# A change to a kernel

A Trainium2 kernel in raw Bass. Each change is traced through the code before it is run; then its result is given, and at the end why.

## The inputs

From the reference program:

~~~python
kernel_name = 'mk_adj_resnorm_d2_adj_256_531f40'
~~~

The reference program's inputs, by name, type and shape:

~~~text
x: float32 [8, 2048, 256]
adj: int32 [8, 2048, 2048]
L0_gnn_W: float32 [512, 256]
L0_gnn_b: float32 [256]
L1_gnn_W: float32 [256, 256]
L1_gnn_a1: float32 [32]
L1_gnn_a2: float32 [32]
L1_gnn_edge_emb: float32 [50, 8]
L1_gnn_ln_gamma: float32 [256]
L1_gnn_ln_beta: float32 [256]
~~~

## The kernel

This version passes the check below. Parts that the changes do not touch are left out, as marked.

~~~python
import numpy as np
import concourse.bass as bass
from concourse import mybir
from contextlib import ExitStack
F32 = mybir.dt.float32
BF16 = mybir.dt.bfloat16
I32 = mybir.dt.int32
ALU = mybir.AluOpType
ACT = mybir.ActivationFunctionType
AX = mybir.AxisListType.X
P = 128
B, N, C = 8, 2048, 256
H, DH = 8, 32
T = N // P
TOP = 25
PART = 13
LIST = 32
CH = N // 16
CAND = 16 * 8
ROW = C + H
MARK = 4096.0
FAR = -1.0e30
# ... lines 23 to 34 stand in the diff
    _at = RING_AT[-1] + SLOTS[len(RING_AT) - 1] if RING_AT else 0
    RING_AT.append(_at if _at + _k <= RING else 0)
RING_AT += [RING - SLOTS[-1] - SLOTS[-2], RING - SLOTS[-1]]
def _overlap(u, w):
    return RING_AT[u] < RING_AT[w] + SLOTS[w] and RING_AT[w] < RING_AT[u] + SLOTS[u]
BACK = [min(d for d in range(1, 5) if d == 4 or _overlap(u, (u - d) % T)) for u in range(T)]
SORT_AT = 12
LATE_AT = 4
def build(nc, x, adj, w0, b0, w1, a1, a2, emb, gamma, beta, out):
    ctx = ExitStack()
    with ctx:
# ... lines 46 to 51 left out
        def dram(name, width):
            return nc.dram_tensor(name, (B * N, width), F32).ap()
        agg_d = dram("agg_d", C)
        x1_d = dram("x1_d", C)
        table_d = dram("table_d", ROW)
        first_d = nc.dram_tensor("first_d", (N, ROW), F32).ap()
        att_d = dram("att_d", C)
# ... lines 59 to 61 left out
        adj_i = [sb(f"adj_i{q}", [P, N], I32) for q in range(2)]
        adj_h2 = sb("adj_h2", [P, 2 * N], BF16)
        adj_h = [adj_h2[:, N * q:N * (q + 1)] for q in range(2)]
# ... lines 65 to 72 left out
        wide = sb("wide", [P, T * ROW])
        moved = sb("moved", [P, T * LIST])
        fill = sb("fill", [P, T * LIST])
# ... lines 76 to 88 left out
        ring = sb("ring", [P, RING * ROW])
# ... lines 90 to 102 left out
        tab = [sb(f"tab{q}", [P, ROW]) for q in range(2)]
# ... lines 104 to 113 left out
        w1_s = sb("w1_s", [P, 2, ROW + H])
        b0_s = sb("b0_s", [1, C])
        b1_s = sb("b1_s", [1, ROW + H])
        a1_s = sb("a1_s", [P, DH])
        a2_s = sb("a2_s", [P, DH])
# ... lines 119 to 121 left out
        mark_h = sb("mark_h", [P, P], BF16)
        ones_h = sb("ones_h", [64, P], BF16)
        value_row = sb("value_row", [P, N])
        cols_h = sb("cols_h", [64, N], BF16)
# ... lines 126 to 140 left out
        cols_i = wide[:, N:2 * N].bitcast(I32)
        all_g = wide[:, 0:PART * C]
        mask = adj_i[1][:, :].bitcast(F32)
        heat = adj_h2[:, :].bitcast(F32)
        graph_tab = wide[:, :]
        heat_t = adj_i[0][:, :].bitcast(F32)
        score_p = [pb(f"score_p{h}", [P, N // 2]) for h in range(2)]
# ... lines 148 to 153 left out
        weights_ld = sem("weights_ld")
        consts_done = sem("consts_done")
        weights_done = sem("weights_done")
# ... lines 157 to 216 left out
        def need(eng, s, value):
            if not isinstance(value, int) or value > 0:
                eng.wait_ge(s, value)
        def hold(eng, s, value):
            if not isinstance(value, int):
                eng.wait_ge(s, value)
                eng.sem_inc(passed, 1)
            elif value > 0:
                eng.wait_ge(s, value)
        half, hl = T // 2, T // 2 * LIST
        def landed(eng, dma_sem, count, to):
            eng.wait_ge(dma_sem, count)
            eng.sem_clear(dma_sem)
            eng.sem_inc(to, 1)
        def tile_at(u, width):
            return ring[:, RING_AT[u] * ROW:RING_AT[u] * ROW + SLOTS[u] * width]
        def gathered(order_b, u):
            return 16 * (order_b * sum(SLOTS[u % 4::4]) + sum(SLOTS[u % 4:u + 1:4]))
        def two_back(n, t):
            return n - 1 if t else n
# ... lines 237 to 247 stand in the diff
            stage2(B - 1, True, True)
            stage2(B, False, True)
        block = ctx.enter_context(nc.Block())
        @block.sync
        def _(sp):
            sp.dma_start(w0_s[:, :, :], w0.rearrange("(c p) n -> p c n", p=P)).then_inc(weights_ld, 16)
            sp.dma_start(w1_s[:, :, 0:C], w1.rearrange("(c p) n -> p c n", p=P)).then_inc(weights_ld, 16)
            sp.dma_start(b0_s[:, :], b0.rearrange("(a n) -> a n", a=1)).then_inc(weights_ld, 16)
            sp.dma_start(a1_s[:, :], a1.rearrange("(a n) -> a n", a=1).broadcast_to([P, DH])).then_inc(weights_ld, 16)
            sp.dma_start(a2_s[:, :], a2.rearrange("(a n) -> a n", a=1).broadcast_to([P, DH])).then_inc(weights_ld, 16)
            sp.dma_start(gam[:, :], gamma.rearrange("(a n) -> a n", a=1).broadcast_to([P, C])).then_inc(weights_ld, 16)
            sp.dma_start(bet[:, :], beta.rearrange("(a n) -> a n", a=1).broadcast_to([P, C])).then_inc(weights_ld, 16)
            sp.wait_ge(consts_done, 1)
            sp.dma_start(b1_s[:, ROW:ROW + H], emb[1:2, :]).then_inc(weights_ld, 16)
            def load_adj(b, t):
                n, q = b * T + t, t % 2
                need(sp, cast_done, n - 1)
                sp.dma_start(adj_i[q][:, :], adj_rows[tile_rows(b, t), :]).then_inc(adj_ld[q], 16)
            def search_again(b):
                hold(sp, flag_ready, 2 * b + 1)
                over = sp.value_load(flag_i[0:1, bass.ds(2 * b, 1)])
                with sp.If(over > 0):
                    with sp.Fori(0, T) as t:
                        sp.wait_ge(again_used, b * T + t)
                        sp.dma_start(adj_i[0][:, :], adj_rows[bass.ds(b * N + t * P, P), :])\
# ... lines 273 to 277 left out
            def load_pair(b, t):
                n, q = b * T + t, t % 2
                if t == 0:
                    hold(sp, graph_out, b + 1)
                need(sp, x1_ready, two_back(n, t))
                sp.dma_start(pair[q][:, 0:C], x_rows[tile_rows(b, t), :]).then_inc(pair_ld[q], 16)
                sp.dma_start(pair[q][:, C:2 * C], agg_d[tile_rows(b, t), :]).then_inc(pair_ld[q], 16)
            def store_table(b, t):
                n, q = b * T + t, t % 2
                sp.wait_ge(tab_ready, n + 1)
                sp.dma_start(x1_d[tile_rows(b, t), :], x1[q][:, :]).then_inc(tab_out[q], 16)
                sp.dma_start(table_d[tile_rows(b, t), :], tab[q][:, :]).then_inc(tab_out[q], 16)
                if t == T - 1:
# ... lines 291 to 301 stand in the diff
                        if not t_f:
                            load_pair(b - 1, 0)
                        if t_f < T - 1:
                            load_pair(b - 1, t_f + 1)
# ... lines 306 to 317 stand in the diff
                hold(sp, flag_ready, 2 * b + 2)
                many = sp.value_load(flag_i[0:1, bass.ds(2 * b + 1, 1)])
                with sp.If(many > 0):
                    sp.dma_start(graph_tab.rearrange("p (t c) -> p t c", c=ROW),
                                 table_d[bass.ds(b * N, N), :].rearrange("(t p) c -> p t c", p=P))\
                        .then_inc(dense_dma, 16)
                    landed(sp, dense_dma, 16, dense_tab)
                    with sp.Fori(0, T) as t:
                        sp.wait_ge(dense_mask, b * T + t)
                        sp.dma_start(adj_i[0][:, :], adj_rows[bass.ds(b * N + t * P, P), :])\
# ... lines 328 to 330 left out
                        sp.dma_start(att_d[bass.ds(b * N + t * P, P), :], all_res[:, :])\
# ... lines 332 to 337 left out
            def load_pair2(b, t):
# ... lines 339 to 342 left out
                sp.dma_start(pair[q][:, 0:C], att_d[tile_rows(b, t), :]).then_inc(pair_ld[q], 16)
# ... lines 344 to 348 left out
            def stage2(b, reduce, finish):
                t_f = 0
                for u in range(T):
                    for _ in range(FINISH[u] if finish else 0):
# ... lines 353 to 360 left out
                if finish:
                    store_final(b - 1, T - 1)
            program(sp, stage1, bridge, stage2)
            for q in range(2):
                sp.wait_ge(final_out[q], 16 * B * T // 2)
        @block.gpsimd
        def _(pool):
            steps = 0
            def step(last):
                nonlocal steps
                steps += 1
# ... lines 372 to 399 stand in the diff
            assert steps == CONSTS
            redone = pool.alloc_register("redone")
            pool.reg_mov(redone, 0)
            def gather(b, u, table, width, order_b):
                n, before = order_b * T + u, order_b * T + u - BACK[u] + 1
                if table is x_rows:
                    hold(pool, rows_used0, before)
                elif isinstance(order_b, int) and order_b == B and u < BACK[u]:
                    pool.wait_ge(rows_used0, before)
                else:
                    hold(pool, rows_used, before - B * T)
                for k in range(SLOTS[u]):
                    at = u * LIST + k
                    pool.indirect_dma_start(
                        out=tile_at(u, width)[:, k * width:(k + 1) * width], out_offset=None, in_=table,
                        in_offset=bass.IndirectOffsetOnAxis(ap=idx_cur[:, at:at + 1], axis=0),
                        bounds_check=B * N - 1, oob_is_err=False).then_inc(rows_ld[u % 4], 16)
            def scatter(order_b, u, to):
                n, q = order_b * T + u, u % 2
                hold(pool, res_ready, n + 1)
                pool.indirect_dma_start(
                    out=to, out_offset=bass.IndirectOffsetOnAxis(ap=own_cur[:, u:u + 1], axis=0),
                    in_=res[q][:, :], in_offset=None, bounds_check=B * N - 1,
                    oob_is_err=False).then_inc(res_out[q], 16)
            def redo(b):
                hold(pool, flag_ready, 2 * b + 2)
                many = pool.value_load(flag_i[0:1, bass.ds(2 * b + 1, 1)])
                with pool.If(many > 0):
                    for q in range(2):
                        hold(pool, res_out[q], 16 * half * (b + 1))
                    with pool.Fori(0, T) as u:
                        for part, slots in enumerate((range(PART), range(PART, TOP))):
                            hold(pool, redo_idx, 2 * (b * T + u) + part + 1)
                            for i, k in enumerate(slots):
                                pool.indirect_dma_start(
                                    out=all_g[:, i * C:(i + 1) * C], out_offset=None, in_=x_rows,
                                    in_offset=bass.IndirectOffsetOnAxis(ap=all_idx[:, k:k + 1], axis=0),
                                    bounds_check=B * N - 1, oob_is_err=False).then_inc(redo_dma, 16)
# ... lines 438 to 441 left out
                        pool.indirect_dma_start(
                            out=agg_d, out_offset=bass.IndirectOffsetOnAxis(ap=all_own[:, :], axis=0),
                            in_=all_res[:, :], in_offset=None, bounds_check=B * N - 1,
                            oob_is_err=False).then_inc(redo_dma, 16)
                        pool.reg_add(redone, redone, 16)
                        pool.wait_ge(redo_dma, redone)
                        pool.sem_inc(redo_out, 1)
                with pool.Else():
                    pool.sem_inc(redo_ld, 2 * T)
                    pool.sem_inc(redo_out, T)
            def end_graph(order_b):
# ... lines 453 to 459 stand in the diff
                    if u == T // 2:
# ... lines 461 to 475 stand in the diff
                for u in range(1, T):
# ... lines 477 to 483 stand in the diff
                        hold(pool, early_ready, B + b + 1)
                        pool.wait_ge(table_ready, B)
                    if u == T // 2:
# ... lines 487 to 497 stand in the diff
        @block.scalar
        def _(act):
            def cast(b, t):
                n, q = b * T + t, t % 2
                act.wait_ge(adj_ld[q], 16 * (b * (T // 2) + t // 2 + 1))
                need(act, score_ready, 2 * n - 2)
                act.activation(adj_h[q], adj_i[q][:, :], ACT.Copy,
                               accum_out=degree[:, bass.ds(n, 1)]).then_inc(cast_done, 1)
            def finish_a(b, t):
                n = b * T + t
# ... lines 508 to 510 left out
            def finish_b(b, t):
# ... lines 512 to 518 left out
                act.activation(tab[q][:, :], wh_p[:, 0:ROW], ACT.Copy)
                act.activation(self_s[:, bass.ds(n * H, H)], wh_p[:, ROW:ROW + H], ACT.Copy)\
                    .then_inc(tab_ready, 1)
                if t == T - 1:
                    act.wait_ge(summed, n + 1)
                    act.activation(mean_wh[:, bass.ds(b * C, C)], sum_p[:, 0:C], ACT.Copy,
                                   scale=1.0 / N).then_inc(mean_ready, 1)
            def finish(b, t):
                finish_a(b, t)
                if t:
                    finish_b(b, t - 1)
                act.wait_ge(var_ready, b * T + t + 1)
# ... lines 531 to 544 stand in the diff
                    for _ in range(FINISH[u]):
                        finish(B - 1, t_f)
                        t_f += 1
                    exps(0, u)
            def exps(b, u):
                n, w = b * T + u, SLOTS[u] * H
                act.wait_ge(logits_ready, n + 1)
                act.activation(pr[:, 0:w], e[:, 0:w], ACT.Exp).then_inc(exp_ready, 1)
            def elu(b, t):
                n = b * T + t
                act.wait_ge(norm_ready, n + 1)
                act.activation(neg[:, :], z[:, :], ACT.Relu, scale=-1.0)
                act.drain()
# ... lines 558 to 561 left out
            def dense(b):
# ... lines 563 to 565 left out
                with act.If(many > 0):
                    with act.Fori(0, T) as t:
                        with act.Fori(0, H) as h:
# ... lines 569 to 581 left out
            def stage2(b, reduce, finish):
                t_f = 0
                dense(b - 1)
                for u in range(T):
                    if FINISH[u] and not t_f:
                        root(b - 1, 0)
                    if reduce:
                        exps(b, u)
                    for _ in range(FINISH[u]):
                        elu(b - 1, t_f)
                        t_f += 1
                        root(b - 1, t_f)
# ... lines 594 to 602 stand in the diff
                for h in range(2):
                    need(pe, score_used, 2 * n + h - 1)
                    for c in range(2):
                        o = score_p[h][:, 512 * c:512 * (c + 1)]
                        at = slice(1024 * h + 512 * c, 1024 * h + 512 * (c + 1))
                        pe.matmul(o, mark_h[:, :], adj_h[q][:, at], start=True, stop=False)
                        last = pe.matmul(o, ones_h[:, :], cols_h[:, at], start=False, stop=True)
                    last.then_inc(score_ready, 1)
            def sum_flag(k, col):
                pe.wait_ge(flag_put, k)
# ... lines 613 to 630 left out
            def finish_b(b, t):
# ... lines 632 to 639 left out
                pe.matmul(wh_p[:, 0:ROW + H], ones[0:1, :], b1_s[0:1, :], start=True, stop=False)
                for c in range(2):
                    last = pe.matmul(wh_p[:, 0:ROW + H], x1_t[:, P * c:P * (c + 1)], w1_s[:, c, :],
# ... lines 643 to 649 left out
            def finish(b, t):
                finish_a(b, t)
                if t:
                    finish_b(b, t - 1)
                if t == T - 1:
                    finish_b(b, t)
            def attend(b, u):
                n, q = (B + b) * T + u, u % 2
                pe.wait_ge(rows_weighted, b * T + u + 1)
                need(pe, res_ready, n - 1)
                for k in range(SLOTS[u]):
# ... lines 661 to 677 stand in the diff
                    for _ in range(FINISH[u]):
                        finish(B - 1, t_f)
                        t_f += 1
                    attend(0, u)
            def dense(b):
                hold(pe, dense_out, T * b)
                pe.wait_ge(flag_ready, 2 * b + 2)
                many = pe.value_load(flag_i[0:1, bass.ds(2 * b + 1, 1)])
                with pe.If(many > 0):
                    hold(pe, dense_tab, b + 1)
                    with pe.Fori(0, T) as t:
                        for h in range(H):
                            m = (b * T + t) * H + h
                            pe.wait_ge(dense_e, m)
                            for c in range(T):
                                last = pe.matmul(
                                    score_p[c // 8][:, P * (c % 8):P * (c % 8 + 1)],
                                    graph_tab[:, c * ROW + C + h:c * ROW + C + h + 1].broadcast_to([P, P]),
# ... lines 696 to 706 left out
                            for c in range(T):
                                last = pe.matmul(sum_p[:, h * DH:(h + 1) * DH],
                                                 heat_t[:, P * c:P * (c + 1)],
                                                 graph_tab[:, c * ROW + h * DH:c * ROW + (h + 1) * DH],
# ... lines 711 to 714 left out
                    pe.sem_inc(dense_turn, 4 * T * H)
                    pe.sem_inc(dense_att, T * H)
            def stage2(b, reduce, finish_):
                dense(b - 1)
                for u in range(T if reduce else 0):
                    attend(b, u)
            program(pe, stage1, bridge, stage2)
        @block.vector
        def _(dve):
            v = nc.vector
# ... lines 725 to 743 stand in the diff
                    settle()
                    if r < 3:
                        v.match_replace(src, put(r), src, 0.0)
                        settle()
            def search(b, t):
                n = b * T + t
                settle()
                for h in range(2):
                    hold(dve, score_ready, 2 * n + h + 1)
                    for c in range(8):
                        at = 8 * (8 * h + c)
                        last = v.max(cand[:, at:at + 8], score_p[h][:, CH * c:CH * (c + 1)])
                    last.then_inc(score_used, 1)
                settle()
                v.tensor_reduce(eighth[:, t:t + 1],
                                cand[:, :].rearrange("p (c k) -> p c k", k=8)[:, :, 7], AX, ALU.max)
                settle()
                top_lists(cand[:, :], lambda r: lists[:, t * LIST + 8 * r:t * LIST + 8 * r + 8])
            def search_again(b):
                settle()
                v.tensor_reduce(flag_in[:, 1:2], eighth[:, :], AX, ALU.max)
                settle()
                v.tensor_scalar(flag_in[:, 0:1], flag_in[:, 1:2], MARK, None, ALU.is_gt)\
# ... lines 767 to 772 left out
                with dve.If(over > 0):
                    with dve.Fori(0, T) as t:
                        dve.wait_ge(again_ld, b * T + t + 1)
                        v.tensor_tensor(wide[:, 0:N], adj_i[0][:, :], value_row[:, :], ALU.mult)\
                            .then_inc(again_used, 1)
                        settle()
                        top_lists(wide[:, 0:N], lambda r: top[:, 8 * r:8 * r + 8])
# ... lines 780 to 784 left out
            def sort(b):
                at, cur = bass.ds(b * T, T), bass.ds(b * T * LIST, T * LIST)
                v.scalar_tensor_tensor(key[:, :], degree[:, at], float(T), rev[:, :],
                                       ALU.mult, ALU.add)
# ... lines 789 to 796 left out
                v.tensor_tensor(pick, order[:, :].unsqueeze(2).broadcast_to([P, T, T]),
                                key[:, :].unsqueeze(1).broadcast_to([P, T, T]), ALU.is_equal)
                settle()
                for i in range(2):
                    prod = wide[:, 0:hl * T].rearrange("p (u k t) -> p u k t", k=LIST, t=T)
                    v.tensor_tensor(prod, pick[:, half * i:half * (i + 1), :].unsqueeze(2)
                                    .broadcast_to([P, half, LIST, T]),
                                    lists[:, :].rearrange("p (t k) -> p k t", k=LIST).unsqueeze(1)
                                    .broadcast_to([P, half, LIST, T]), ALU.mult)
                    settle()
                    v.tensor_reduce(moved[:, hl * i:hl * (i + 1)],
                                    wide[:, 0:hl * T].rearrange("p (a t) -> p a t", t=T), AX, ALU.add)
                    settle()
                prod2 = small[:, :].rearrange("p (u t) -> p u t", t=T)
                v.tensor_tensor(prod2, pick, tno[:, :].unsqueeze(1).broadcast_to([P, T, T]), ALU.mult)
                settle()
                v.tensor_reduce(tile_of[:, :], prod2, AX, ALU.add)
                settle()
                first = moved[:, :].rearrange("p (u k) -> p u k", k=LIST)[:, :, 0:1]\
                    .broadcast_to([P, T, LIST])
                m3 = moved[:, :].rearrange("p (u k) -> p u k", k=LIST)
                v.scalar_tensor_tensor(fill[:, :].rearrange("p (u k) -> p u k", k=LIST), m3, MARK,
                                       first, ALU.is_le, ALU.mult)
                v.tensor_tensor(order[:, :], order[:, :], tile_of[:, :], ALU.add)
                v.tensor_scalar(own[:, :], tile_of[:, :], float(P), row_p[:, 0:1], ALU.mult, ALU.add)
                settle()
                v.scalar_tensor_tensor(moved[:, :], moved[:, :], MARK, moved[:, :],
                                       ALU.is_gt, ALU.mult)
                v.tensor_scalar(deg_all[:, at], order[:, :], float(T - 1), 1.0 / T,
                                ALU.subtract, ALU.mult)
                v.tensor_scalar(own_all[:, at], own[:, :], base_b[:, bass.ds(b, 1)], None, ALU.add)
                settle()
                v.tensor_tensor(moved[:, :], moved[:, :], fill[:, :], ALU.add)
                v.tensor_scalar(low_all[:, at], deg_all[:, at], float(TOP), LOWEST, ALU.is_gt, ALU.mult)
                v.tensor_scalar(has_all[:, at], deg_all[:, at], 0.5, None, ALU.is_gt)
                v.tensor_scalar(hasnt_all[:, at], deg_all[:, at], 0.5, None, ALU.is_lt)
                v.tensor_tensor(key[:, :], deg_all[:, at], slots_c[:, :], ALU.subtract)
                settle()
                v.tensor_scalar(moved[:, :], moved[:, :], -1.0, MARK + N, ALU.mult, ALU.add)
                v.tensor_reduce(key2[:, 0:1], key[:, :], AX, ALU.max)
                settle()
                v.tensor_scalar(idx_all[:, cur], moved[:, :], float(N - 1), base_b[:, bass.ds(b, 1)],
                                ALU.min, ALU.add)
# ... lines 840 to 859 left out
            def max_tile(b, u):
                n, q, k = b * T + u, u % 2, SLOTS[u]
                settle()
                wait_rows(b, u)
                v.tensor_reduce(y[:, :], tile_at(u, C).rearrange("p (k c) -> p c k", c=C),
                                AX, ALU.max).then_inc(rows_used0, 1)
                hold(dve, res_out[q], 16 * (b * half + u // 2))
                settle()
                v.tensor_scalar(res[q][:, :], y[:, :], low_all[:, bass.ds(n, 1)],
                                has_all[:, bass.ds(n, 1)], ALU.max, ALU.mult).then_inc(res_ready, 1)
            def variance(src, j, last=None):
# ... lines 871 to 874 left out
                return v.tensor_scalar(var[:, j:j + 1], mv[:, 2 * j + 1:2 * j + 2], EPS, None, ALU.add)
            def normal(dst, src, j):
                return v.tensor_scalar(dst, src, mv[:, 2 * j:2 * j + 1], rstd[:, j:j + 1],
                                       ALU.subtract, ALU.mult)
            def finish_a(b, t):
# ... lines 880 to 882 left out
                v.scalar_tensor_tensor(z[:, :], lin_p[:, 0:C], 0.0, pair[q][:, 0:C], ALU.max, ALU.add)
# ... lines 884 to 893 left out
            def redo(b):
# ... lines 895 to 898 left out
                with dve.If(many > 0):
                    with dve.Fori(0, T) as u:
# ... lines 901 to 904 left out
                        v.drain().then_inc(redo_idx, 1)
                        hold(dve, redo_ld, 2 * n + 1)
                        v.tensor_reduce(y[:, :], all_g.rearrange("p (k c) -> p c k", c=C),
                                        AX, ALU.max)
                        v.drain().then_inc(redo_idx, 1)
                        hold(dve, redo_ld, 2 * n + 2)
                        v.tensor_reduce(y2[:, :], all_g[:, 0:(TOP - PART) * C]
                                        .rearrange("p (k c) -> p c k", c=C), AX, ALU.max)
                        settle()
                        v.tensor_tensor(y[:, :], y[:, :], y2[:, :], ALU.max)
                        settle()
                        v.tensor_scalar(all_res[:, :], y[:, :], low_all[:, bass.ds(n, 1)],
                                        has_all[:, bass.ds(n, 1)], ALU.max, ALU.mult)
                        v.drain().then_inc(redo_res, 1)
                with dve.Else():
# ... lines 920 to 943 stand in the diff
                        if i:
                            finish_a(b - 1, t_f)
                        finish_b(b - 1, t_f)
# ... lines 947 to 952 stand in the diff
                pick = picks[:, bass.ds(b * T * T, T * T)].rearrange("p (u t) -> p u t", t=T)
                v.tensor_tensor(prod, pick.unsqueeze(2).broadcast_to([P, T, H, T]),
                                self_s[:, bass.ds(b * T * H, T * H)]
                                .rearrange("p (t h) -> p h t", h=H).unsqueeze(1)
                                .broadcast_to([P, T, H, T]), ALU.mult)
                v.tensor_tensor(far_cur[:, :].rearrange("p (u k) -> p u k", k=LIST),
                                kno[:, :].unsqueeze(1).broadcast_to([P, T, LIST]),
                                deg_all[:, bass.ds(b * T, T)].unsqueeze(2).broadcast_to([P, T, LIST]),
                                ALU.is_ge)
                settle()
                v.tensor_reduce(self_cur[:, :], wide[:, 0:T * H * T].rearrange("p (a t) -> p a t", t=T),
                                AX, ALU.add)
                v.tensor_scalar(far_cur[:, :], far_cur[:, :], FAR, None, ALU.mult)
                settle()
            def weights(b, u, fb, ft):
                q, k = u % 2, SLOTS[u]
                g3 = tile_at(u, ROW).rearrange("p (k c) -> p k c", c=ROW)
# ... lines 970 to 975 left out
                if b is not None:
                    wait_rows(B + b, u)
                    v.tensor_tensor(e3, g3[:, :, C:ROW], self_cur[:, u * H:(u + 1) * H].unsqueeze(1)
                                    .broadcast_to([P, k, H]), ALU.add)
# ... lines 980 to 982 left out
                if b is not None:
                    v.scalar_tensor_tensor(e[:, 0:k * H], e[:, 0:k * H], 0.2, e[:, 0:k * H],
                                           ALU.mult, ALU.max)
# ... lines 986 to 990 left out
                if b is not None:
                    v.tensor_tensor(e3, e3, far_cur[:, u * LIST:u * LIST + k].unsqueeze(2)
                                    .broadcast_to([P, k, H]), ALU.add)
                if item:
                    v.tensor_tensor(z[:, :], z[:, :], gam[:, :], ALU.mult)
                settle()
                if b is not None:
                    v.tensor_reduce(mx[:, :], e3.rearrange("p k h -> p h k"), AX, ALU.max)
                if item:
                    v.tensor_tensor(z[:, :], z[:, :], bet[:, :], ALU.add).then_inc(norm_ready, 1)
                if b is not None:
                    settle()
                    v.tensor_tensor(e3, e3, mx[:, :].unsqueeze(1).broadcast_to([P, k, H]),
                                    ALU.subtract).then_inc(logits_ready, 1)
            def combine(b, u):
# ... lines 1006 to 1008 left out
                v.scalar_tensor_tensor(res[q][:, :], mean_wh[:, bass.ds(b * C, C)],
                                       hasnt_all[:, bass.ds(n, 1)], att_p[q], ALU.mult, ALU.add)\
                    .then_inc(res_ready, 1)
            def attend(b, u, fb, ft):
                item = ft is not None
                if b is not None:
                    n, q, k = b * T + u, u % 2, SLOTS[u]
                    g3 = tile_at(u, ROW).rearrange("p (k c) -> p k c", c=ROW)
# ... lines 1017 to 1020 left out
                    v.tensor_reduce(su[:, :], p3.rearrange("p k h -> p h k"), AX, ALU.add)
# ... lines 1022 to 1024 left out
                if item:
                    hold(dve, elu_ready, fb * T + ft + 1)
                    v.scalar_tensor_tensor(y2[:, :], z[:, :], 0.0, neg[:, :], ALU.max, ALU.add)
                settle()
                if b is not None:
                    v.tensor_scalar(su[:, :], su[:, :], has_all[:, bass.ds(n, 1)], None, ALU.mult)
                if item:
                    v.scalar_tensor_tensor(y2[:, :], y2[:, :], -1.0, pair[ft % 2][:, C:2 * C],
                                           ALU.add, ALU.add).then_inc(pair_used, 1)
                settle()
                if b is not None:
                    v.tensor_tensor(p3, p3, su[:, :].unsqueeze(1).broadcast_to([P, k, H]), ALU.mult)
# ... lines 1037 to 1042 left out
                if b is not None:
                    g4 = g3[:, :, 0:C].rearrange("p k (h d) -> p k h d", d=DH)
                    v.tensor_tensor(g4, g4, p3.unsqueeze(3).broadcast_to([P, k, H, DH]), ALU.mult)\
                        .then_inc(rows_weighted, 1)
                if item:
# ... lines 1048 to 1050 left out
                    for j in range(0 if ft < T - 1 else 1, 2):
                        v.tensor_scalar(var[:, j:j + 1], mv[:, 2 * j + 1:2 * j + 2], EPS, None, ALU.add)
                    v.drain().then_inc(var_ready, 1)
# ... lines 1054 to 1062 left out
            def dense(b):
                hold(dve, dense_out, T * b)
                v.drain().then_inc(dense_go, 1)
                hold(dve, flag_ready, 2 * b + 2)
                many = dve.value_load(flag_i[0:1, bass.ds(2 * b + 1, 1)])
                with dve.If(many > 0):
                    with dve.Fori(0, T) as t:
# ... lines 1070 to 1072 left out
                        v.tensor_scalar(mask, adj_i[0][:, :], -FAR, FAR, ALU.mult, ALU.add)\
                            .then_inc(dense_mask, 1)
                        settle()
                        with dve.Fori(0, H) as h:
# ... lines 1077 to 1079 left out
                            for g in range(2):
                                v.tensor_scalar(heat[:, 1024 * g:1024 * (g + 1)], score_p[g][:, :],
                                                self_s[:, bass.ds(m, 1)], None, ALU.add)
                            settle()
                            v.scalar_tensor_tensor(heat, heat, 0.2, heat, ALU.mult, ALU.max)
                            settle()
                            v.tensor_tensor(heat, heat, mask, ALU.add)
                            settle()
                            v.tensor_reduce(peak[:, :], heat, AX, ALU.max)
                            settle()
                            v.tensor_scalar(peak[:, :], peak[:, :], -1.0, None, ALU.mult)
                            v.drain().then_inc(dense_e, 1)
# ... lines 1092 to 1097 left out
                        v.tensor_scalar(su[:, :], su[:, :], lone[:, 0:1], None, ALU.mult)
                        settle()
                        v.tensor_tensor(y[:, :].rearrange("p (h d) -> p h d", d=DH),
                                        sum_p[:, 0:C].rearrange("p (h d) -> p h d", d=DH),
                                        su[:, :].unsqueeze(2).broadcast_to([P, H, DH]), ALU.mult)
                        settle()
                        v.scalar_tensor_tensor(all_res[:, :], mean_wh[:, bass.ds(b * C, C)],
                                               lone[:, 1:2], y[:, :], ALU.mult, ALU.add)
                        v.drain().then_inc(dense_res, 1)
# ... lines 1107 to 1111 left out
            def bridge():
# ... lines 1113 to 1115 left out
                for u in range(T):
# ... lines 1117 to 1129 left out
                    if u == SORT_AT:
                        early_lists(1, B + 1)
            def stage2(b, reduce, finish):
                t_f = 0
                if reduce:
                    graph_terms(b)
                if isinstance(b, int) and b == B:
# ... lines 1137 to 1140 left out
                rb = b if reduce else None
                for u in range(T):
                    if reduce and u == LATE_AT:
                        late_lists(b, B + b)
                    if FINISH[u] and not t_f:
# ... lines 1146 to 1148 left out
                        v.drain().then_inc(var_ready, 1)
# ... lines 1150 to 1153 left out
                    for _ in range(1, FINISH[u]):
# ... lines 1155 to 1157 left out
                    if reduce and u == SORT_AT and not (isinstance(b, int) and b == B - 1):
                        early_lists(b + 1, B + b + 1)
                last_norm(b - 1)
            program(dve, stage1, bridge, stage2)
_INS = ["x", "adj", "L0_gnn_W", "L0_gnn_b", "L1_gnn_W", "L1_gnn_a1", "L1_gnn_a2",
        "L1_gnn_edge_emb", "L1_gnn_ln_gamma", "L1_gnn_ln_beta"]
def kernel(**inputs):
# ... lines 1165 to 1175 left out
    out = nc.dram_tensor("out_dram", (B, N, C), _mybir.dt.float32, kind="ExternalOutput").ap()
# ... lines 1177 to 1179 left out
~~~

## The check

Each version is built for the chip and then run in the instruction-level simulator with its race detector on. The run must end, and the outputs must be finite and agree with the reference within bounds. A version can fail by a data race, a semaphore race, a deadlock, NaN or inf, wrong values, a read of memory that it has not written, or a refusal by the build. The simulator fills memory that was never written with NaN and refuses most reads of bytes that still belong to an earlier tile.

## Change 1, to the kernel above

~~~diff
--- before.py
+++ after.py
@@ -23,12 +23,16 @@
 LOWEST = -3.0e38
 EPS = 1e-5
 SLOTS = [25, 19, 17, 15, 14, 13, 13, 12, 12, 11, 11, 10, 10, 9, 8, 8]
-SEARCH = [2, 2, 2, 2, 1, 1, 1, 1, 1, 1, 1, 1, 0, 0, 0, 0]
+SEARCH = [3, 2, 2, 1, 1, 1, 1, 1, 1, 1, 1, 1, 0, 0, 0, 0]
 FINISH = [0, 1, 1, 1, 1, 1, 1, 1, 1, 1, 1, 1, 1, 1, 1, 2]
-def ahead(u, lead):
-    done = min(sum(SEARCH[:u]) + lead, T) if u else 0
-    return range(done, min(sum(SEARCH[:u + 1]) + lead, T))
+def ahead(b, u, lead, search, more):
+    begun = 0 if isinstance(b, int) and b == -1 else lead
+    done = min(sum(SEARCH[:u]) + lead, T) if u else begun
+    here = range(done, min(sum(SEARCH[:u + 1]) + lead, T)) if search else []
+    then = range(lead) if more and u == SORT_AT + 1 else []
+    return [(b + 1, t) for t in here] + [(b + 2, t) for t in then]
 CONSTS = 22 + T
+SCORE_CONSTS = 8
 RING = sum(SLOTS[:3])
 RING_AT = []
 for _k in SLOTS[:-2]:
@@ -237,11 +241,12 @@
         def tile_rows(b, t):
             return bass.ds(b * N + t * P, P)
         def program(eng, stage1, bridge, stage2):
-            stage1(-1, True, False, False)
-            stage1(0, True, True, False)
-            with eng.Fori(1, B - 1) as b:
-                stage1(b, True, True, True)
-            stage1(B - 1, False, True, True)
+            stage1(-1, True, False, False, True)
+            stage1(0, True, True, False, True)
+            with eng.Fori(1, B - 2) as b:
+                stage1(b, True, True, True, True)
+            stage1(B - 2, True, True, True, False)
+            stage1(B - 1, False, True, True, False)
             bridge()
             with eng.Fori(1, B - 1) as b:
                 stage2(b, True, True)
@@ -291,11 +296,11 @@
                     for q in range(2):
                         sp.wait_ge(tab_out[q], 16 * T * (b + 1))
                     sp.sem_inc(table_ready, 1)
-            def stage1(b, search, reduce, finish):
+            def stage1(b, search, reduce, finish, more):
                 t_f = 0
                 for u in range(T):
-                    for t in ahead(u, 4) if search else []:
-                        load_adj(b + 1, t)
+                    for at in ahead(b, u, 4, search, more) if u <= SORT_AT else []:
+                        load_adj(*at)
                     if search and u == SORT_AT:
                         search_again(b + 1)
                     for _ in range(FINISH[u] if finish else 0):
@@ -306,12 +311,14 @@
                         if t_f:
                             store_table(b - 1, t_f - 1)
                         t_f += 1
+                    for at in ahead(b, u, 4, search, more) if u > SORT_AT else []:
+                        load_adj(*at)
                 if finish:
                     store_table(b - 1, T - 1)
             def bridge():
                 sp.wait_ge(table_ready, 1)
                 sp.dma_start(first_d, table_d[0:N, :]).then_inc(first_out, 16)
-                stage1(B, False, False, True)
+                stage1(B, False, False, True, False)
             def dense(b):
                 hold(sp, graph_out, B + b + 1)
                 hold(sp, dense_go, b + 1)
@@ -372,28 +379,29 @@
                 last.then_inc(consts_done, 1)
                 pool.wait_ge(consts_done, steps)
             step(pool.memset(b1_s[:, :], 0.0))
+            step(pool.memset(mark_h[:, :], 0.0))
+            step(pool.memset(ones_h[:, :], 1.0))
+            step(pool.memset(cols_i[0:64, :], 0))
+            step(pool.affine_select(out=mark_h[:, :], in_=mark_h[:, :], compare_op=ALU.not_equal,
+                                    fill=MARK, base=0, pattern=[[-1, P]], channel_multiplier=1))
+            step(pool.iota(cols_i[0:1, :], pattern=[[-8, N // 8], [0, 8]], base=N, channel_multiplier=0))
+            step(pool.iota(cols_i[32:33, :], pattern=[[0, N // 8], [-1, 8]], base=0, channel_multiplier=0))
+            step(pool.tensor_copy(cols_h[:, :], cols_i[0:64, :]))
+            assert steps == SCORE_CONSTS
             step(pool.memset(ident[:, :], 0.0))
             step(pool.memset(ones[:, :], 1.0))
-            step(pool.memset(mark_h[:, :], 0.0))
-            step(pool.memset(ones_h[:, :], 1.0))
-            step(pool.memset(cols_i[:, :], 0))
             for u in range(T):
                 step(pool.memset(slots_c[:, u:u + 1], float(SLOTS[u])))
             step(pool.iota(c_i[:, 0:T], pattern=[[1, T]], base=0, channel_multiplier=0))
             step(pool.iota(c_i[:, T:T + LIST], pattern=[[1, LIST]], base=0, channel_multiplier=0))
             step(pool.iota(c_i[:, 48:49], pattern=[[0, 1]], base=0, channel_multiplier=1))
             step(pool.iota(c_i[:, 49:49 + B], pattern=[[N, B]], base=0, channel_multiplier=0))
-            step(pool.iota(cols_i[0:1, :], pattern=[[-8, N // 8], [0, 8]], base=N, channel_multiplier=0))
-            step(pool.iota(cols_i[32:33, :], pattern=[[0, N // 8], [-1, 8]], base=0, channel_multiplier=0))
             step(pool.affine_select(out=ident[:, :], in_=ident[:, :], compare_op=ALU.not_equal,
                                     fill=1.0, base=0, pattern=[[-1, P]], channel_multiplier=1))
-            step(pool.affine_select(out=mark_h[:, :], in_=mark_h[:, :], compare_op=ALU.not_equal,
-                                    fill=MARK, base=0, pattern=[[-1, P]], channel_multiplier=1))
             step(pool.tensor_copy(tno[:, :], c_i[:, 0:T]))
             step(pool.tensor_copy(kno[:, :], c_i[:, T:T + LIST]))
             step(pool.tensor_copy(row_p[:, :], c_i[:, 48:49]))
             step(pool.tensor_copy(base_b[:, :], c_i[:, 49:49 + B]))
-            step(pool.tensor_copy(cols_h[:, :], cols_i[0:64, :]))
             step(pool.iota(cols_i[:, :], pattern=[[-1, N]], base=int(MARK) + N, channel_multiplier=0))
             step(pool.tensor_copy(value_row[:, :], cols_i[:, :]))
             step(pool.tensor_scalar(rev[:, :], tno[:, :], -1.0, float(T - 1), ALU.mult, ALU.add))
@@ -453,7 +461,7 @@
                 for q in range(2):
                     hold(pool, res_out[q], 16 * (T // 2) * (order_b + 1))
                 pool.sem_inc(graph_out, 1)
-            def stage1(b, search, reduce, finish):
+            def stage1(b, search, reduce, finish, more):
                 for u in range(T if reduce else 0):
                     if u == 0:
                         hold(pool, early_ready, b + 1)
@@ -461,15 +469,17 @@
                         hold(pool, late_ready, b + 1)
                     gather(b, u, x_rows, C, b)
                     if u == 0 and finish:
+                        scatter(b - 1, T - 2, agg_d)
                         scatter(b - 1, T - 1, agg_d)
                         redo(b - 1)
                         end_graph(b - 1)
-                    if u:
-                        scatter(b, u - 1, agg_d)
+                    if u > 1:
+                        scatter(b, u - 2, agg_d)
             def bridge():
                 pool.wait_ge(early_ready, B + 1)
                 pool.wait_ge(first_out, 16)
                 gather(0, 0, first_d, ROW, B)
+                scatter(B - 1, T - 2, agg_d)
                 scatter(B - 1, T - 1, agg_d)
                 redo(B - 1)
                 end_graph(B - 1)
@@ -477,7 +487,8 @@
                     if u == T // 2:
                         pool.wait_ge(late_ready, B + 1)
                     gather(0, u, first_d, ROW, B)
-                    scatter(B, u - 1, att_d)
+                    if u > 1:
+                        scatter(B, u - 2, att_d)
             def stage2(b, reduce, finish):
                 for u in range(T if reduce else 0):
                     if u == 0:
@@ -487,11 +498,13 @@
                         hold(pool, late_ready, B + b + 1)
                     gather(b, u, table_d, ROW, B + b)
                     if u == 0 and finish:
+                        scatter(B + b - 1, T - 2, att_d)
                         scatter(B + b - 1, T - 1, att_d)
                         end_graph(B + b - 1)
-                    if u:
-                        scatter(B + b, u - 1, att_d)
+                    if u > 1:
+                        scatter(B + b, u - 2, att_d)
                 if finish and not reduce:
+                    scatter(B + b - 1, T - 2, att_d)
                     scatter(B + b - 1, T - 1, att_d)
                     end_graph(B + b - 1)
             program(pool, stage1, bridge, stage2)
@@ -531,14 +544,14 @@
                 act.activation(std[:, 0:1], var[:, 0:1], ACT.Sqrt).then_inc(std_ready, 1)
                 if t == T - 1:
                     finish_b(b, t)
-            def stage1(b, search, reduce, finish_):
+            def stage1(b, search, reduce, finish_, more):
                 t_f = 0
                 for u in range(T):
-                    for t in ahead(u, 2) if search else []:
-                        cast(b + 1, t)
                     for _ in range(FINISH[u] if finish_ else 0):
                         finish(b - 1, t_f)
                         t_f += 1
+                    for at in ahead(b, u, 2, search, more):
+                        cast(*at)
             def bridge():
                 t_f = 0
                 for u in range(T):
@@ -594,9 +607,7 @@
             program(act, stage1, bridge, stage2)
         @block.tensor
         def _(pe):
-            pe.wait_ge(consts_done, CONSTS)
-            pe.wait_ge(weights_ld, 16 * 8)
-            pe.wait_ge(weights_done, 1)
+            pe.wait_ge(consts_done, SCORE_CONSTS)
             def scores(b, t):
                 n, q = b * T + t, t % 2
                 pe.wait_ge(cast_done, n + 1)
@@ -661,17 +672,23 @@
                     last = pe.matmul(att_p[q], ident[:, :], tile_at(u, ROW)[:, k * ROW:k * ROW + C],
                                      start=(k == 0), stop=(k == SLOTS[u] - 1))
                 last.then_inc(rows_used, 1)
-            def stage1(b, search, reduce, finish_):
+            def stage1(b, search, reduce, finish_, more):
                 t_f = 0
+                begin = isinstance(b, int) and b == -1
                 for u in range(T):
-                    for t in ahead(u, 1) if search else []:
-                        scores(b + 1, t)
                     if search and u == SORT_AT:
+                        if begin:
+                            pe.wait_ge(consts_done, CONSTS)
                         sum_flag(2 * b + 3, 0)
                         sum_flag(2 * b + 4, 1)
                     for _ in range(FINISH[u] if finish_ else 0):
                         finish(b - 1, t_f)
                         t_f += 1
+                    for at in ahead(b, u, 1, search, more):
+                        scores(*at)
+                if begin:
+                    pe.wait_ge(weights_ld, 16 * 8)
+                    pe.wait_ge(weights_done, 1)
             def bridge():
                 t_f = 0
                 for u in range(T):
@@ -725,19 +742,19 @@
             def settle():
                 v.drain()
             v.memset(var[:, :], 1.0)
-            dve.wait_ge(weights_ld, 16 * 8)
-            for a_s, to in ((a2_s, C), (a1_s, ROW)):
-                for c in range(2):
-                    prod = wide[:, C * c:C * (c + 1)].rearrange("p (h d) -> p h d", d=DH)
-                    v.tensor_tensor(prod, w1_s[:, c, 0:C].rearrange("p (h d) -> p h d", d=DH),
-                                    a_s[:, :].unsqueeze(1).broadcast_to([P, H, DH]), ALU.mult)
-                settle()
-                for c in range(2):
-                    prod = wide[:, C * c:C * (c + 1)].rearrange("p (h d) -> p h d", d=DH)
-                    v.tensor_reduce(w1_s[:, c, to:to + H], prod, AX, ALU.add)
-                settle()
-            v.drain().then_inc(weights_done, 1)
-            dve.wait_ge(consts_done, CONSTS)
+            def score_weights():
+                dve.wait_ge(weights_ld, 16 * 8)
+                for a_s, to in ((a2_s, C), (a1_s, ROW)):
+                    settle()
+                    for c in range(2):
+                        prod = wide[:, C * c:C * (c + 1)].rearrange("p (h d) -> p h d", d=DH)
+                        v.tensor_tensor(prod, w1_s[:, c, 0:C].rearrange("p (h d) -> p h d", d=DH),
+                                        a_s[:, :].unsqueeze(1).broadcast_to([P, H, DH]), ALU.mult)
+                    settle()
+                    for c in range(2):
+                        prod = wide[:, C * c:C * (c + 1)].rearrange("p (h d) -> p h d", d=DH)
+                        v.tensor_reduce(w1_s[:, c, to:to + H], prod, AX, ALU.add)
+                v.drain().then_inc(weights_done, 1)
             def top_lists(src, put):
                 for r in range(4):
                     v.max(put(r), src)
@@ -920,24 +937,28 @@
                     dve.sem_inc(redo_idx, 2 * T)
                     dve.sem_inc(redo_res, T)
                 settle()
-            def stage1(b, search_, reduce, finish):
+            def stage1(b, search_, reduce, finish, more):
                 t_s = t_f = 0
                 for u in range(T):
-                    for _ in range(SEARCH[u] if search_ else 0):
-                        search(b + 1, t_s)
-                        t_s += 1
                     if search_ and u == SORT_AT:
+                        if isinstance(b, int) and b == -1:
+                            dve.wait_ge(consts_done, CONSTS)
                         search_again(b + 1)
                         sort(b + 1)
                         settle()
                         early_lists(b + 1, b + 1)
                     if reduce and u == LATE_AT:
                         late_lists(b, b)
-                    if reduce:
+                    if reduce and u:
                         max_tile(b, u)
                     f = FINISH[u] if finish else 0
                     if f:
                         finish_a(b - 1, t_f)
+                    for _ in range(SEARCH[u] if search_ else 0):
+                        search(b + 1, t_s)
+                        t_s += 1
+                    if reduce and not u:
+                        max_tile(b, u)
                     if finish and u == 0:
                         redo(b - 1)
                     for i in range(f):
@@ -947,6 +968,8 @@
                         t_f += 1
                     if u == SORT_AT and reduce and not search_:
                         early_lists(0, B)
+                if isinstance(b, int) and b == -1:
+                    score_weights()
             def graph_terms(b):
                 settle()
                 prod = wide[:, 0:T * H * T].rearrange("p (u h t) -> p u h t", h=H, t=T)
~~~

### Trace

1. The hunks in order.
 - Tables: SEARCH becomes [3,2,2,1×9,0×4]. `ahead` takes `(b, u, lead, search, more)` and returns (graph, tile) pairs. SCORE_CONSTS = 8.
 - `program`: stages -1, 0, 1..B-3 (loop), B-2 and B-1, with `more` False for the last two.
 - SP: `load_adj` stands before the finish block for u <= 12 and after it for u > 12. The bridge call gets a fifth argument.
 - Pool constants: reordered so the score constants come first, with the first `cols_i` memset on 64 partitions.
 - Pool scatters: delayed from u-1 to u-2, with two flushed at u = 0 of the next stage (semaphores res_ready, res_out, graph_out).
 - Act: finish now precedes cast.
 - PE: waits 8 constants at the start, finish precedes scores, and the weight waits move to the end of stage -1.
 - DVE: the weight sums become `score_weights` at the end of stage -1. Searches move behind `finish_a`. `max_tile` at u = 0 moves behind the searches.

2. Constants. Steps 1 to 8 are b1_s, mark_h, ones_h, cols_i memset, affine_select, two iotas and the cols_h copy, so `assert steps == SCORE_CONSTS` holds. After them come ident and ones (2), T slot memsets, 4 iotas, 1 affine_select, 4 copies, then cols_i, value_row and rev (3). The total is 8+2+T+4+1+4+3 = 22+T = CONSTS. Each step waits for its own count, so a wait for 8 covers mark_h, ones_h and cols_h. The later full `cols_i` iota follows the cols_h copy by `pool.wait_ge(consts_done, steps)`.

3. Does a DVE read run before its constants? `search` touches score_p, cand, eighth and lists, none of them a Pool constant. `search_again` and `sort` follow `dve.wait_ge(consts_done, CONSTS)` at u = 12. `score_weights` writes wide[:, 0:512], while cols_i is wide[:, 2048:4096], so they are disjoint. PE reads w1_s only in `finish_b`, after `pe.wait_ge(weights_done, 1)`.

4. Coverage of `ahead`. SEARCH sums to 3+4+9 = 16. With lead 4, stage -1 loads tiles 0..6 of graph 0 at u = 0, then 7,8 at u = 1, and so on. At u = 13 it loads tiles 0..3 of graph 1. Stage 0 begins at tile 4. Stage B-3 prefetches graph B-1, and B-2 prefetches nothing. No tile is doubled or missed.

5. Scatter delay. `max_tile(u)` needs the scatter of u-2 out of res[q]. Pool issues scatter(u-2) at its step u, after gather(u). That gather needs the max of u-BACK, which needs scatter(u-BACK-2), issued at step u-BACK. With BACK at least 1 that lies earlier on the queue. Tiles 14 and 15 are flushed after gather(b, 0), before `end_graph`, which waits for res_out. No cycle arises here.

6. Stages -1 and 0 have no finish work. At u = 1 of stage -1, SP loads tile 7 after cast 5, Act casts 5 after scores through tile 4, and PE scores tile 4 after search 3 begins releasing score_p. DVE searches tiles 0..2 at u = 0 and 3,4 at u = 1. The chain advances.

7. Stage 1 is the first with finish=True, and its b is a loop value. At u = 0, FINISH[0] = 0.
 - SP loads tiles 4..6 of graph 2.
 - Act, lead 2, casts range(2, 5), tiles 2,3,4.
 - After that cast_done stands at 32+5 = 37.

8. SP at u = 1: `ahead` gives range(3+4, 5+4), tiles 7 and 8. Since u <= SORT_AT, these come before the finish block. `need(sp, cast_done, n - 1)` for tile 7 has n = 39, so it waits for 38, meaning cast(2, 5). That is right for the buffer: tiles 5 and 7 share adj_i[1].

9. Act at u = 1: the new order runs `finish(b - 1, t_f)` first, here finish(0, 0), and only then `cast(*at)` for range(5, 7). cast(2, 5) therefore stands behind `act.wait_ge(var_ready, b * T + t + 1)`, which is var_ready >= 1.

10. Who raises var_ready to 1? In this stage it is the DVE's `finish_a(0, 0)`. Its increment is in a left-out line, but its printed line reads `pair[q][:, 0:C]` and `lin_p` to form z, from which the normalisation follows. Could pair[0] already be loaded? The only stage1 calls are `if not t_f: load_pair(b - 1, 0)` and `load_pair(b - 1, t_f + 1)`, inside the loop over FINISH[u]. FINISH[0] is 0, so load_pair(0, 0) is first reached at u = 1, after the `load_adj` loop. No earlier stage has finish set.

11. The cycle is closed. SP sits at load_adj(2, 7), waiting for cast(2, 5). Act sits in finish(0, 0), waiting for var_ready. DVE cannot do finish_a(0, 0) without pair[0], and SP issues load_pair(0, 0) only after load_adj(2, 7). Before the change Act cast tiles ahead of finish within the same u, which let SP pass. The slack is one trip short: Act's u = 0 casts end at tile 4, while SP's u = 1 loads need tiles 5 and 6.

12. Does any other engine break it? cast_done is raised only by Act's `cast` in the printed lines, and Act is one in-order instruction stream. PE and DVE depend on casts or pair data. Graph 2's tile 5 is already loaded, but Act cannot reach it. The stall does not depend on timing.

13. Remaining places. For u > 12 SP loads after its pair loads, so the prefetch does not share this cycle. `search_again` followed by load_adj(1, 0) keeps the order it had between stages -1 and 0; its closing wait is in left-out lines.

14. Weighing: the constants, the scatter shift and the tile coverage close. The SP/Act inversion in the first finishing stage is met on every schedule, with no earlier fault found in stages -1 and 0. The forecast is a deadlock at u = 1 of stage 1.

Verdict before the run: it deadlocks (chance of passing: 4 in 100).

### Result

The version deadlocked.

~~~text
DeadlockException: Deadlock detected!
simulate(): machine quiescent with 5 timeline(s) still parked — deadlock:
  Core 0: PE waits for SP, SP waits for ACT, ACT waits for PE.
  The program has branches, so an instruction said to be still to come may never run.
  Core 0: PE is stuck at I-9873 (EventSemaphore, just before kernel.py:632): pair_ld0 (Sem145) is 0 and must be >= 32. SP I-263 (DMACopy, kernel.py:288) would add 16, but comes 8 instructions after I-22355, where SP is stuck; 111 more instructions would add to it.
  Core 0: SP is stuck at I-22355 (FusedRegOps, just before kernel.py:270): cast_done (Sem106) is 37 and must be >= 38. ACT I-7469 (Activation, kernel.py:517) adds 1 on each pass of its loop, and ACT is stuck in that loop at I-7507; 29 more instructions would add to it.
  Core 0: ACT is stuck at I-7507 (EventSemaphore, just before kernel.py:523): turned (Sem147) is 0 and must be >= 1. PE I-9877 (Matmult, kernel.py:632) would add 1, but comes 4 instructions after I-9873, where PE is stuck; 63 more instructions would add to it.
  Core 0: DVE is stuck at I-16041 (EventSemaphore, just before kernel.py:900): lin_ready (Sem149) is 0 and must be >= 1. PE I-9886 (Matmult, kernel.py:639) would add 1, but comes 11 instructions after I-9873, where PE is stuck; 63 more instructions would add to it.
  Core 0: PL is stuck at I-2862 (EventSemaphore, just before kernel.py:428): res_ready (Sem123) is 18 and must be >= 19. DVE I-15933 (TensorScalarPtr, kernel.py:885) adds 1 on each pass of its loop, and DVE is stuck in that loop at I-16041; 95 more instructions would add to it.
~~~

## Trying a fix

Step 11 found this. SP at cast_done 37, needing 38, is load_adj(2, 7); ACT needs turned >= 1 in finish; PE, which raises turned, needs pair_ld0 >= 32. A repair can let SP reach its pair loads first while keeping ACT's new order.

~~~diff
--- before.py
+++ after.py
@@ -300,6 +300,4 @@
                 t_f = 0
                 for u in range(T):
-                    for at in ahead(b, u, 4, search, more) if u <= SORT_AT else []:
-                        load_adj(*at)
                     if search and u == SORT_AT:
                         search_again(b + 1)
@@ -312,5 +310,5 @@
                             store_table(b - 1, t_f - 1)
                         t_f += 1
-                    for at in ahead(b, u, 4, search, more) if u > SORT_AT else []:
+                    for at in ahead(b, u, 4, search, more):
                         load_adj(*at)
                 if finish:
~~~

At u = 1 both pair loads precede load_adj(2, 7), so finish(0, 0) can end and cast(2, 5) follows. Later trips cast only tiles loaded by the trip before, since SEARCH[u] is at most 2 after u = 0. store_table needs no load of its own trip, and search_again still follows all 16 loads. The counts are unchanged. The risk is a race in the prefetch or the delayed scatters that the deadlock hid. Chance of passing: 85 in 100.

The patched version passed the check.

The pass confirms that this order deadlocks no longer and shows no race in the prefetch or the delayed scatters; it was not run on a chip. It cures the fault but gives up issuing tile loads ahead of pair loads in the trips u = 1 to 7. From u = 2 it also puts them behind the `tab_ready` wait of `store_table`, which the cure did not need. The forecast's "Later trips cast only tiles loaded by the trip before" is false at u = 13, where Act casts tiles 0 and 1, loaded in that trip.

## Why change 1 failed

The deciding rule, from the code and the message, is that each engine's stream is in order: a load cannot pass a wait that stands before it in its own stream. In the passing kernel SP also loaded adjacency tiles first, but Act's `cast(b + 1, t)` stood before its finish, as PE's `scores` and the DVE's `search` stood before theirs, and together these protected SP's order. A chip would hang too: the Trainium skill's page on debugging hangs names unsatisfiable semaphore waits as a cause.

The trace in hindsight. The forecast was right. Steps 7 to 11 decided it.

Step 6 is false: "Act casts 5 after scores through tile 4". `need(act, score_ready, 2 * n - 2)` gives 8, which is tiles 0..3.

Step 11 is false in one place: "Act sits in finish(0, 0), waiting for var_ready". The message parks Act earlier, at `turned`, whose increment comes from PE. The stuck wait lies in left-out lines, and the cycle closes through PE. Step 10 inferred the producer of `var_ready`, whose increment is in a left-out line.

Step 5 is one tile too strict in "the max of u-BACK, which needs scatter(u-BACK-2)". In `max_tile` the reduce raises `rows_used0` before the wait on `res_out`, so that gather needs only the scatters through u-BACK-3. Its conclusion, no cycle, still holds.

The failing run got past stages -1 and 0, as steps 6 and 14 expected. The scatter delay of step 5 passes in the patched version.

To carry over. When one engine's stream is reordered so that its prefetch work follows its finish work, check every other in-order engine that still prefetches first: run the first stage having both, with counts, and see whether a prefetch wait blocks the load that the finish needs.
